# A change to a kernel

A Trainium2 kernel in Tile. Each change is traced through the code before it is run; then its result is given, and at the end why.

## The inputs

The reference program's inputs, by name, type and shape:

~~~text
L0_attn_x: float32 [8, 512, 128]
L0_attn_proj_mat: float32 [8, 128]
L0_attn_Wq: float32 [128, 128]
L0_attn_bq: float32 [128]
L0_attn_Wk: float32 [128, 128]
L0_attn_bk: float32 [128]
L0_attn_Wv: float32 [128, 128]
L0_attn_bv: float32 [128]
L0_attn_Wo: float32 [128, 128]
L0_attn_bo: float32 [128]
L0_ffn_W1: float32 [8, 128, 512]
L0_ffn_b1: float32 [8, 512]
L0_ffn_W2: float32 [8, 512, 128]
L0_ffn_b2: float32 [8, 128]
L0_ffn_Wr: float32 [128, 8]
L0_ffn_br: float32 [8]
~~~

## The kernel

This version passes the check below. Parts that the changes do not touch are left out, as marked.

~~~python
import math
from contextlib import ExitStack
import concourse.bass as bass
import concourse.tile as tile
from concourse import mybir
from concourse.ap import dram_disjoint_views
from concourse.masks import make_identity
from concourse._compat import with_exitstack
F32 = mybir.dt.float32
I32 = mybir.dt.int32
AF = mybir.ActivationFunctionType
ALU = mybir.AluOpType
AX = mybir.AxisListType
ROUND = 12582912.0
# ... lines 15 to 17 left out
def kernel_body(
    ctx: ExitStack,
    tc: tile.TileContext,
    x: bass.AP,
    proj: bass.AP,
    Wq: bass.AP,
    bq: bass.AP,
    Wk: bass.AP,
    bk: bass.AP,
    Wv: bass.AP,
    bv: bass.AP,
    Wo: bass.AP,
    bo: bass.AP,
    W1: bass.AP,
    b1: bass.AP,
    W2: bass.AP,
    b2: bass.AP,
    Wr: bass.AP,
    br: bass.AP,
    out: bass.AP,
):
    nc = tc.nc
    B, L, D = x.shape
    P = 128
    DH, M = proj.shape
    H = D // DH
    NC = L // P
    E, _, FF = W1.shape
    NF = FF // P
# ... lines 47 to 56 left out
                return ins
            return call
    pe, act, dve, pool = (InOrder(e) for e in (nc.tensor, nc.scalar, nc.vector, nc.gpsimd))
    const = ctx.enter_context(tc.tile_pool(name="const", bufs=1))
    io = ctx.enter_context(tc.tile_pool(name="io", bufs=2))
    seq = ctx.enter_context(tc.tile_pool(name="seq", bufs=1))
# ... lines 63 to 69 stand in the diff
    ps_f = ctx.enter_context(tc.tile_pool(name="ps_f", bufs=3, space=bass.MemoryType.PSUM))
    phase_banks = ExitStack()
    ps_p = phase_banks.enter_context(
        tc.tile_pool(name="ps_p", bufs=1, space=bass.MemoryType.PSUM)
    )
    def mm(*args, **kwargs):
        pe.matmul(*args, **kwargs)
# ... lines 77 to 80 left out
    def fbank(name):
        return ps_f.tile([P, 512], F32, tag="f", name=name)
    def act_copy(dst, src):
        act.activation(dst, src, AF.Identity)
    xs = {}
    def load_x(b):
        t = io.tile([P, NC, D], F32, tag="x", name=f"x_{b}", bufs=3)
# ... lines 88 to 90 left out
    wnat = const.tile([P, 4, D], F32, name="wnat")
    for i, w in enumerate((Wq, Wk, Wv, Wo)):
        nc.scalar.dma_start(out=wnat[:, i, :], in_=w)
    ident = const.tile([P, P], F32, name="ident")
    make_identity(nc, ident)
    def column(value, name):
        t = const.tile([P, 1], F32, name=name)
        nc.gpsimd.memset(t, value)
        return t
    magic = column(ROUND, "magic")
    halfpi = column(math.pi / 2, "halfpi")
# ... lines 102 to 106 left out
    euler = column(math.e, "euler")
    low = column(-3e38, "low")
    def small_wide(t):
        return t.to_broadcast([P, NC])
    mask = const.tile([P, NJ], F32, name="mask")
    nc.vector.tensor_reduce(
        mask, ident.rearrange("p (g j d) -> p j g d", j=NJ, d=DH), AX.XY, ALU.add
    )
    prep = const.tile([P, M], F32, name="prep")
    for h in range(H):
        nc.sync.dma_start(out=prep[DH * h : DH * (h + 1), :], in_=proj)
    pbd = const.tile([P, NJ * M], F32, name="pbd")
    nc.vector.tensor_tensor(
        pbd.rearrange("p (j m) -> p j m", m=M),
        prep.unsqueeze(1).to_broadcast([P, NJ, M]),
        mask.unsqueeze(2).to_broadcast([P, NJ, M]),
        ALU.mult,
    )
    cmask = const.tile([P, NJ, D], F32, name="cmask")
    nc.gpsimd.memset(cmask, 0.0)
    for j in range(NJ):
        nc.gpsimd.memset(
            cmask[:, j, :].rearrange("p (g j d) -> p g j d", j=NJ, d=DH)[:, :, j, :], 1.0
        )
    NB = E * NF
    brow = const.tile([NB + 2, P], F32, name="brow")
# ... lines 133 to 140 stand in the diff
    nc.gpsimd.dma_start(out=bob, in_=bo.partition_broadcast(P))
    brb = const.tile([P, E], F32, name="brb")
    nc.gpsimd.dma_start(out=brb, in_=br.partition_broadcast(P))
    wr = const.tile([P, E], F32, name="wr")
    nc.gpsimd.dma_start(out=wr, in_=Wr)
    b2s = const.tile([E, D], F32, name="b2s")
    nc.gpsimd.dma_start(out=b2s, in_=b2)
    desc = const.tile([P, NC, E], F32, name="desc")
# ... lines 149 to 175 stand in the diff
    nc.gpsimd.memset(ones, 1.0)
    ltri = const.tile([P, P], F32, name="ltri")
# ... lines 178 to 195 stand in the diff
    wT = const.tile([P, 4, D], F32, name="wT")
    dve.tensor_copy(wT.rearrange("p i d -> p (i d)"), wps)
    bps = fbank("bps")
    tr(bps[:, 0 : NB + 2], brow, ident[: NB + 2, : NB + 2])
    bcol = const.tile([P, NB + 2], F32, name="bcol")
    dve.tensor_copy(bcol, bps[:, 0 : NB + 2])
    scale = 1.0 / (2.0 * math.pi * math.sqrt(DH))
    bqk = const.tile([P, 2], F32, name="bqk")
    dve.tensor_scalar(bqk, bcol[:, NB : NB + 2], scale, None, ALU.mult)
    bdiag = const.tile([P, NF, E * E], F32, name="bdiag")
    nc.gpsimd.memset(bdiag, 0.0)
# ... lines 207 to 224 stand in the diff
    def shifts():
        sps = fbank("sps")
        for e in range(E):
            wst = stage(slice(e, e + 1), f"wsh_{e}")
            for c in range(NF):
                mm(
                    sps[0:E, 0:D],
                    bdiag[:, c, ts(e, E)],
                    wst[:, FF + D * c : FF + D * (c + 1)],
                    start=(e == 0 and c == 0),
                    stop=(e == E - 1 and c == NF - 1),
                )
            yield
        dve.tensor_tensor(shift, sps[0:E, 0:D], b2s, ALU.add)
# ... lines 239 to 243 left out
    def front_dve(p, r):
        dve.scalar_tensor_tensor(
            r, r, ROUND, p.rearrange("p g n -> p (g n)"), ALU.subtract, ALU.subtract
        )
    def absolute(r, name):
        f = feat.tile([P, 2, NG * 512], F32, tag="f", name="f" + name)
        dve.tensor_scalar(
            f[:, 1, :].bitcast(I32), r.bitcast(I32), 0x7FFFFFFF, None, ALU.bitwise_and
        )
        return f
    def stats(z, mv, chunks):
        st = small.tile([P, NC, 6], F32, tag="st", name="st", bufs=4)
# ... lines 256 to 258 left out
    def inverse(mv, eng):
        ve = small.tile([P, NC], F32, tag="ve", name="ve")
        pool.tensor_tensor(ve, mv[:, :, 1], small_wide(eps), ALU.add)
        rs = small.tile([P, NC], F32, tag="rs", name="rs")
        pool.tensor_tensor(rs, ve, small_wide(mhalf), ALU.pow)
        nw = small.tile([P, NC], F32, tag="nw", name="nw")
        eng.tensor_tensor(nw, rs, rs, ALU.mult)
        eng.tensor_tensor(nw, nw, ve, ALU.mult)
        eng.tensor_scalar(nw, nw, mhalf, onehalf, ALU.mult, ALU.add)
        eng.tensor_tensor(rs, rs, nw, ALU.mult)
        nb = small.tile([P, NC], F32, tag="nb", name="nb")
        eng.tensor_tensor(nb, mv[:, :, 0], rs, ALU.mult)
        eng.tensor_tensor(nb, nb, small_wide(mone), ALU.mult)
        return rs, nb
    def normalize(dst, z, rs, nb, eng):
        for c in range(NC):
            if eng is dve and c % 2:
# ... lines 276 to 279 left out
                continue
# ... lines 281 to 283 left out
    class Sequence:
# ... lines 285 to 356 left out
        def phases(self, i):
            p = ps_p.tile([P, NG, 512], F32, tag="p", name=f"p{'kq'[i >= NC]}_{self.b}_{i}")
            for g in range(NG):
                r0 = 32 * g
# ... lines 361 to 366 left out
        def products(self, i, cs, f):
            if i < NC:
                if i == 0 and cs == 0:
                    self.kvT = abank(f"kvT_{self.b}")
                for j in range(NJ):
                    for g in range(NG):
                        r0 = 32 * g
# ... lines 374 to 381 left out
            else:
# ... lines 383 to 385 left out
                for g in range(NG):
                    r0 = 32 * g
# ... lines 388 to 394 left out
        def v_kvT(self):
            self.kvs = seq.tile([P, 2 * M], F32, tag="kvs", name=f"kvs_{self.b}")
            dve.tensor_scalar(self.kvs, self.kvT[:, 0 : 2 * M], 1.0 / M, None, ALU.mult)
        def p_kv(self):
            self.kps = fbank(f"kvps_{self.b}")
            for cs in range(2):
                tr(self.kps[:, ts(cs)], self.kvs[:, ts(cs)], ident)
        def v_kv(self):
            self.kv = seq.tile([P, 2, NJ, D], F32, tag="kv", name=f"kv_{self.b}")
            dve.tensor_tensor(
# ... lines 405 to 407 left out
                .unsqueeze(2)
                .to_broadcast([P, 2, NJ, D]),
                cmask.unsqueeze(1).to_broadcast([P, 2, NJ, D]),
                ALU.mult,
            )
        def v_aT(self):
            self.aT = seq.tile([P, L], F32, tag="aT", name=f"aT_{self.b}")
            act_copy(self.aT, self.oT)
        def p_z(self):
            self.zps = fbank(f"zps_{self.b}")
            for c in range(NC):
                mm(self.zps[:, ts(c)], self.aT[:, ts(c)], wT[:, 3, :], start=True, stop=True)
        def v_z(self):
            self.z = seq.tile([P, NC, D], F32, tag="z", name=f"z_{self.b}")
            dve.tensor_tensor(
                self.z, self.zps.rearrange("p (c d) -> p c d", d=D), self.xb, ALU.add
            )
            self.mv = small.tile([P, NC, 2], F32, tag="mv", name=f"mv_{self.b}")
            stats(self.z, self.mv, range(NC))
        def v_y(self):
            rs, nb = inverse(self.mv, self.side)
            self.y = keep.tile([P, NC, D], F32, tag="y", name=f"y_{self.b}", bufs=3)
            normalize(self.y, self.z, rs, nb, self.side)
        def p_yT(self):
            self.yps = fbank(f"yT_ps_{self.b}")
            for c in range(NC):
                tr(self.yps[:, ts(c)], self.y[:, c, :], ident)
        def v_yT(self):
            self.yT = seq.tile([P, L], F32, tag="yT", name=f"yT_{self.b}")
            act_copy(self.yT, self.yps)
        def p_route(self):
            self.lps = fbank(f"lps_{self.b}")
            for c in range(NC):
                mm(
                    self.lps[:, E * c : E * (c + 1)], self.yT[:, ts(c)], wr,
                    start=True, stop=True,
                )
        def v_route(self):
            shape = [P, NC, E]
            lg = small.tile(shape, F32, tag="lg", name=f"lg_{self.b}")
            dve.tensor_tensor(
                lg,
                self.lps[:, 0 : NC * E].rearrange("p (c e) -> p c e", e=E),
                brb.unsqueeze(1).to_broadcast(shape),
# ... lines 452 to 459 stand in the diff
                return a.unsqueeze(2).to_broadcast(shape)
            m = small.tile([P, NC], F32, tag=f"m{n}", name=f"m{n}_{self.b}")
            dve.tensor_reduce(m, src, AX.X, ALU.max)
            q = small.tile(shape, F32, tag=f"q{n}", name=f"q{n}_{self.b}")
            dve.tensor_tensor(q, src, wide(m), ALU.is_equal)
# ... lines 465 to 473 stand in the diff
            def wide(a):
                return a.unsqueeze(2).to_broadcast(shape)
            def stile(tag):
# ... lines 477 to 494 stand in the diff
                )
            self.g.members.append(self)
            self.w = keep.tile([P, 2, NC], F32, tag="w", name=f"w_{b}")
            d = col("d")
            pool.tensor_tensor(d, m2, m1, ALU.subtract)
            pool.tensor_tensor(d, small_wide(euler), d, ALU.pow)
            s = col("sum")
            pool.tensor_tensor(s, d, small_wide(one), ALU.add)
            pool.tensor_tensor(self.w[:, 0, :], s, small_wide(mone), ALU.pow)
            pool.tensor_tensor(self.w[:, 1, :], d, self.w[:, 0, :], ALU.mult)
            self.ww = stile("ww")
            pool.tensor_tensor(self.ww, oh1, wide(self.w[:, 0, :]), ALU.mult)
            ow = stile("ow")
            pool.tensor_tensor(ow, oh2, wide(self.w[:, 1, :]), ALU.mult)
            pool.tensor_tensor(self.ww, self.ww, ow, ALU.add)
        def p_rank(self):
            n = NC * E
            self.rps = fbank(f"rps_{self.b}")
            mm(
                self.rps[:, 0:n], ltri, self.chosen.rearrange("p c e -> p (c e)"),
                start=True, stop=False,
            )
            mm(
                self.rps[:, 0:n], ones, self.before[:, 0:NC, :].rearrange("p c e -> p (c e)"),
                start=False, stop=True,
            )
# ... lines 521 to 532 stand in the diff
                tr(self.tps[0:E, ts(c)], self.ww[:, c, :], ident)
        def v_wT(self):
            self.wTt = seq.tile([E, L], F32, tag="wTt", name=f"wTt_{self.b}")
            act_copy(self.wTt, self.tps[0:E, :])
        def p_acc(self):
            self.cps = fbank(f"cps_{self.b}")
            for c in range(NC):
                mm(self.cps[:, ts(c)], self.wTt[:, ts(c)], shift, start=True, stop=True)
        def v_acc(self):
            self.acc = keep.tile([P, NC, D], F32, tag="acc", name=f"acc_{self.b}")
            dve.tensor_tensor(
                self.acc, self.cps.rearrange("p (c d) -> p c d", d=D), self.y, ALU.add
            )
        def finish(self, F):
            self.side = dve if self.b == B - 1 else pool
            at(F, "e3", self.v_aT)
            at(F, "b3", self.p_z)
            at(F + 1, "e1", self.v_z)
            at(F + 1, "e2", self.v_y)
            if self.b == B - 1:
                at(F + 1, "b2", self.p_yT)
                at(F + 1, "e3", self.v_yT)
                at(F + 1, "b3", self.p_route)
                at(F + 2, "e1", self.v_route)
# ... lines 557 to 562 stand in the diff
                at(F + 3, "e1", self.v_acc)
                return
            at(F + 2, "b2", self.p_yT)
            at(F + 2, "e3", self.v_yT)
            at(F + 2, "b3", self.p_route)
            at(F + 3, "e1", self.v_route)
# ... lines 569 to 593 stand in the diff
                    dve.scalar_tensor_tensor(
                        self.acc[:, c, :], self.got[k][:, c, :], self.w[:, k, c : c + 1],
                        self.acc[:, c, :], ALU.mult, ALU.add,
                    )
# ... lines 598 to 620 stand in the diff
            rs, nb = inverse(mv, dve)
            normalize(o, self.acc, rs, nb, dve)
            nc.sync.dma_start(out=out[self.b].rearrange("(p c) d -> p c d", c=NC), in_=o)
        def v_out(self):
            self.mv = small.tile([P, NC, 2], F32, tag="mv", name=f"mvo_{self.b}")
            stats(self.acc, self.mv, range(NC))
        def store(self):
            rs, nb = inverse(self.mv, self.side)
            o = io.tile([P, NC, D], F32, tag="o", name=f"o_{self.b}")
            normalize(o, self.acc, rs, nb, self.side)
            nc.sync.dma_start(out=out[self.b].rearrange("(p c) d -> p c d", c=NC), in_=o)
    class Group:
# ... lines 633 to 743 stand in the diff
                tr(self.yps[k][:, ts(i)], self.yg[k][:, i, :], ident)
            del self.yg[k]
            used["load"] += 1
            feed()
        def v_blocks(self):
            for k, ps in list(self.yps.items()):
                n = P * min(4, NT[self.i] - 4 * k)
                self.yT[k] = slots.tile([P, 4 * P], F32, tag="yTg", name=f"yTg_{self.i}_{k}")
                dve.tensor_copy(self.yT[k][:, 0:n], ps[:, 0:n])
                del self.yps[k]
        def p_hidden(self, bank=None):
            t = self.next
            self.next += 1
            if bank is None:
                bank = fbank(f"hps_{self.i}_{t}")
            w = self.w.pop(t)
            for c in range(NF):
                mm(bank[:, ts(c)], w[:, ts(c)], self.yT[t // 4][:, ts(t % 4)], start=True, stop=True)
            used["weights"] += 1
            feed()
            self.hidden.append((t, w, bank))
        def v_maxes(self):
            for t, w, bank in self.hidden:
                hT = slots.tile([P, NF, P], F32, tag="hT", name=f"hT_{self.i}_{t}")
# ... lines 768 to 774 stand in the diff
            self.hidden = []
        def p_answers(self):
            for t, w, bank, hT in self.maxed:
                for c in range(NF):
                    mm(
                        bank[:, 0:D],
                        hT[:, c, :],
                        w[:, FF + D * c : FF + D * (c + 1)],
                        start=(c == 0),
                        stop=(c == NF - 1),
                    )
                self.answered.append((t, bank))
# ... lines 787 to 814 stand in the diff
    loads = [(g, k) for g in all_groups for k in range((NT[g.i] + 3) // 4)]
    stages = [(g, t) for g in all_groups for t in range(NT[g.i])]
    used = {"load": 0, "weights": 0}
    begun = {"load": 0, "weights": 0}
    def feed():
# ... lines 820 to 826 stand in the diff
    waiting = []
    credit = 0.0
    def experts_vector():
        for g in list(waiting):
            g.v_answers()
            g.v_maxes()
            g.v_blocks()
    def experts_tensor(slot):
# ... lines 835 to 850 stand in the diff
        nonlocal prev, older
        p = s.phases(i) if s else None
        r = front_act(p, f"_{s.b}_{i}") if s else None
        experts_vector()
        run("e1")
        f1 = absolute(prev[2], f"_{prev[0].b}_{prev[1]}") if prev else None
        experts_tensor("b1")
        run("b1")
        experts_vector()
        run("e2")
        if older:
            older[0].products(older[1], 0, older[2])
        if prev:
            act.activation(f1[:, 0, :], prev[2], AF.Sin, scale=-TWO_PI)
        if s:
            front_dve(p, r)
        experts_tensor("b2")
        run("b2")
        if older:
            older[0].products(older[1], 1, older[2])
        experts_vector()
        run("e3")
        if prev:
            act.activation(f1[:, 1, :], f1[:, 1, :], AF.Sin, bias=halfpi, scale=-TWO_PI)
        experts_tensor("b3")
        run("b3")
        older = (prev[0], prev[1], f1) if prev else None
        prev = (s, i, r) if s else None
# ... lines 879 to 884 stand in the diff
        if b + 1 < B:
            seqs[b + 1].prepare(s0 + NC)
        at(s0 + NC + 1, "e3", s.v_kvT)
        at(s0 + NC + 1, "b3", s.p_kv)
        at(s0 + NC + 2, "e1", s.v_kv)
        s.finish(s0 + NS + 1)
        for i in range(NS):
            now = s0 + i
# ... lines 893 to 933 stand in the diff
    return slice(i * size, (i + 1) * size)
_INS = [
    "L0_attn_x", "L0_attn_proj_mat", "L0_attn_Wq", "L0_attn_bq", "L0_attn_Wk", "L0_attn_bk",
    "L0_attn_Wv", "L0_attn_bv", "L0_attn_Wo", "L0_attn_bo", "L0_ffn_W1", "L0_ffn_b1",
    "L0_ffn_W2", "L0_ffn_b2", "L0_ffn_Wr", "L0_ffn_br",
]
_OUTS = [((8, 512, 128), "float32")]
def kernel(**inputs):
# ... lines 942 to 948 left out
    for name in _INS:
        a = _np.ascontiguousarray(inputs[name])
        arrays[f"in_{name}_dram"] = a
        args.append(nc.dram_tensor(f"in_{name}_dram", a.shape, _mybir.dt.from_np(a.dtype), kind="ExternalInput").ap())
    for i, (shape, dtype) in enumerate(_OUTS):
        dt = _mybir.dt.from_np(_np.dtype(dtype))
        args.append(nc.dram_tensor(f"out_{i}_dram", shape, dt, kind="ExternalOutput").ap())
# ... lines 956 to 958 left out
    got = tuple(r.results[0][f"out_{i}_dram"] for i in range(len(_OUTS)))
    return got[0]
~~~

## The check

Each version is built for the chip and then run in the instruction-level simulator with its race detector on. The run must end, and the outputs must be finite and agree with the reference within bounds. A version can fail by a data race, a semaphore race, a deadlock, NaN or inf, wrong values, a read of memory that it has not written, or a refusal by the build. The simulator fills memory that was never written with NaN and refuses most reads of bytes that still belong to an earlier tile. Tile gives a tile its slot at its first write; tiles of one tag take their slots in the order in which the code first writes them, while other ready work may be reordered; a deadlock over slots is found when the kernel is built.

## Change 1, to the kernel above

~~~diff
--- before.py
+++ after.py
@@ -63,7 +63,7 @@
     small = ctx.enter_context(tc.tile_pool(name="small", bufs=2))
     feat = ctx.enter_context(tc.tile_pool(name="feat", bufs=2))
     wpool = ctx.enter_context(tc.tile_pool(name="wpool", bufs=4))
-    keep = ctx.enter_context(tc.tile_pool(name="keep", bufs=5))
+    keep = ctx.enter_context(tc.tile_pool(name="keep", bufs=B))
     slots = ctx.enter_context(tc.tile_pool(name="slots", bufs=3))
     groups = ctx.enter_context(tc.tile_pool(name="groups", bufs=3))
     ps_a = ctx.enter_context(tc.tile_pool(name="ps_a", bufs=1, space=bass.MemoryType.PSUM))
@@ -133,8 +133,6 @@
     nc.scalar.dma_start(out=brow[0:NB, :], in_=b1.rearrange("e (c f) -> (e c) f", f=P))
     nc.scalar.dma_start(out=brow[NB : NB + 1, :], in_=bq.unsqueeze(0))
     nc.scalar.dma_start(out=brow[NB + 1 : NB + 2, :], in_=bk.unsqueeze(0))
-    b1s = const.tile([E, FF], F32, name="b1s")
-    nc.scalar.dma_start(out=b1s, in_=b1)
     bvb = const.tile([P, D], F32, name="bvb")
     nc.gpsimd.dma_start(out=bvb, in_=bv.partition_broadcast(P))
     bob = const.tile([P, D], F32, name="bob")
@@ -149,27 +147,31 @@
     for e in range(E):
         nc.gpsimd.memset(desc[:, :, e : e + 1], float(E - e))
     load_x(1)
-    wcat = tc.dram_tile([E, P, FF + NF * D], F32, name="wcat")
+    WN = FF + NF * D
+    wcat = tc.dram_tile([E, P, WN + NF], F32, name="wcat")
     for e in range(E):
         nc.sync.dma_start(out=wcat[e, :, 0:FF], in_=W1[e])
         nc.sync.dma_start(
-            out=wcat[e, :, FF:].rearrange("p (c d) -> p c d", d=D),
+            out=wcat[e, :, FF:WN].rearrange("p (c d) -> p c d", d=D),
             in_=W2[e].rearrange("(c p) d -> p c d", p=P),
         )
     load_x(2)
     gstart = [sum(GROUPS[:i]) for i in range(len(GROUPS))]
     NT = [NC * 2 * n + E - 1 for n in GROUPS]
-    zero = const.tile([P, 4 * D], F32, name="zero")
+    full = [NC * n for n in GROUPS]
+    pages = [f * (E - 1) + t for f, t in zip(full, NT)]
+    assert L % P == 0
+    zero = const.tile([P, 8 * D], F32, name="zero")
     nc.gpsimd.memset(zero, 0.0)
-    ys_d, os_d = [], []
-    for i, n in enumerate(NT):
-        ys_d.append(tc.dram_tile([n * P, D], F32, name=f"ys_{i}"))
-        os_d.append(tc.dram_tile([n * P, D], F32, name=f"os_{i}"))
-    def clear(i):
-        for t0 in range(0, NT[i], 4):
-            k = min(4, NT[i] - t0)
+    ys_d = [tc.dram_tile([n * P, D], F32, name=f"ys_{i}") for i, n in enumerate(pages)]
+    views = [dram_disjoint_views(d, 2 * NC * n + t) for d, n, t in zip(ys_d, GROUPS, NT)]
+    def clear(i, e):
+        n = full[i] if e + 1 < E else NT[i]
+        for t0 in range(0, n, 8):
+            k = min(8, n - t0)
+            r0 = P * (full[i] * e + t0)
             nc.sync.dma_start(
-                out=ys_d[i][t0 * P : (t0 + k) * P, :].rearrange("(p k) d -> p (k d)", k=k),
+                out=ys_d[i][r0 : r0 + k * P, :].rearrange("(p k) d -> p (k d)", k=k),
                 in_=zero[:, 0 : k * D],
             )
     ones = const.tile([P, P], F32, name="ones")
@@ -178,18 +180,18 @@
     nc.gpsimd.affine_select(
         ltri, ones, pattern=[[1, P]], compare_op=ALU.is_gt, fill=0.0, base=0, channel_multiplier=-1
     )
-    upto = const.tile([P, E, E], F32, name="upto")
-    nc.gpsimd.memset(upto, 0.0)
+    below = const.tile([P, E + 1, E], F32, name="below")
+    nc.gpsimd.memset(below, 0.0)
     for e in range(E):
-        nc.gpsimd.memset(upto[:, e, 0 : e + 1], 1.0)
+        nc.gpsimd.memset(below[:, e + 1, 0 : e + 1], 1.0)
+    page0 = const.tile([P, len(GROUPS), E], F32, name="page0")
+    for i in range(len(GROUPS)):
+        for e in range(E):
+            nc.gpsimd.memset(page0[:, i, e : e + 1], float(full[i] * e))
     ramp_i = const.tile([P, max(NT)], I32, name="ramp_i")
     nc.gpsimd.iota(ramp_i, pattern=[[1, max(NT)]], base=0, channel_multiplier=0)
     ramp = const.tile([P, max(NT)], F32, name="ramp")
     nc.gpsimd.tensor_copy(ramp, ramp_i)
-    own_i = const.tile([P, 1], I32, name="own_i")
-    nc.gpsimd.iota(own_i, pattern=[[0, 1]], base=0, channel_multiplier=1)
-    own = const.tile([P, 1], F32, name="own")
-    nc.gpsimd.tensor_copy(own, own_i)
     wps = fbank("wps")
     for i in range(4):
         tr(wps[:, ts(i)], wnat[:, i, :], ident)
@@ -207,18 +209,28 @@
     nc.vector.tensor_copy(
         bdiag[:, :, :: E + 1], bcol[:, 0:NB].rearrange("p (e c) -> p c e", c=NF)
     )
-    nb1s = const.tile([E, FF], F32, name="nb1s")
-    nc.vector.tensor_scalar(nb1s, b1s, -1.0, None, ALU.mult)
+    nb1c = const.tile([P, NB], F32, name="nb1c")
+    nc.vector.tensor_scalar(nb1c, bcol[:, 0:NB], -1.0, None, ALU.mult)
+    nc.sync.dma_start(
+        out=wcat[:, :, WN:].rearrange("e p c -> p e c"),
+        in_=nb1c.rearrange("p (e c) -> p e c", c=NF),
+    )
     tasks = {}
     now = 0
     def at(step, slot, fn):
         assert (step, SLOTS.index(slot)) >= (now, 0), (step, slot)
         tasks.setdefault((step, slot), []).append(fn)
+    def spread(step, slot, fns):
+        i = SLOTS.index(slot)
+        for fn in fns:
+            at(step + i // len(SLOTS), SLOTS[i % len(SLOTS)], fn)
+            i += 1
+        return step + i // len(SLOTS)
     def run(slot):
         for fn in tasks.pop((now, slot), ()):
             fn()
     def stage(index, name):
-        t = wpool.tile([P, FF + NF * D], F32, tag="w", name=name)
+        t = wpool.tile([P, WN + NF], F32, tag="w", name=name)
         nc.sync.dma_start(out=t, in_=wcat[index].rearrange("o p n -> (o p) n"))
         return t
     shift = const.tile([E, D], F32, name="shift")
@@ -452,8 +464,8 @@
                 ALU.add,
             )
             self.lg = lg
-            self.m1, oh1 = self.first_max(lg, 1)
-            self.oh = (oh1,)
+            self.oh = small.tile([P, 2, NC, E], F32, tag="oh", name=f"oh_{self.b}")
+            self.m1 = self.first_max(lg, 1)
         def first_max(self, src, n):
             shape = [P, NC, E]
             def wide(a):
@@ -465,9 +477,8 @@
             dve.tensor_tensor(q, q, desc, ALU.mult)
             qm = small.tile([P, NC], F32, tag=f"qm{n}", name=f"qm{n}_{self.b}")
             dve.tensor_reduce(qm, q, AX.X, ALU.max)
-            oh = self.g.rows("oh", 2)[:, n - 1, self.c0 : self.c0 + NC, :]
-            dve.tensor_tensor(oh, q, wide(qm), ALU.is_equal)
-            return m, oh
+            dve.tensor_tensor(self.oh[:, n - 1, :, :], q, wide(qm), ALU.is_equal)
+            return m
         def v_second(self):
             b, eng = self.b, self.side
             shape = [P, NC, E]
@@ -477,18 +488,17 @@
                 return small.tile(shape, F32, tag=tag, name=f"{tag}_{b}")
             def col(tag):
                 return small.tile([P, NC], F32, tag=tag, name=f"{tag}_{b}")
-            (oh1,), m1 = self.oh, self.m1
+            m1, oh1, oh2 = self.m1, self.oh[:, 0, :, :], self.oh[:, 1, :, :]
             l2 = stile("l2")
             dve.scalar_tensor_tensor(l2, oh1, -3e38, self.lg, ALU.mult, ALU.add)
-            m2, oh2 = self.first_max(l2, 2)
-            self.oh = (oh1, oh2)
+            m2 = self.first_max(l2, 2)
             self.chosen = small.tile(shape, F32, tag="chosen", name=f"chosen_{b}")
             eng.tensor_tensor(self.chosen, oh1, oh2, ALU.add)
             self.before = small.tile([P, NC + 1, E], F32, tag="before", name=f"before_{b}")
             if self.g.members:
                 eng.tensor_copy(self.before[:, 0, :], self.g.members[-1].before[:, NC, :])
             else:
-                eng.memset(self.before[:, 0, :], 0.0)
+                eng.tensor_copy(self.before[:, 0, :], page0[:, self.g.i, :])
             for c in range(NC):
                 eng.tensor_tensor(
                     self.before[:, c + 1, :], self.before[:, c, :], self.chosen[:, c, :], ALU.add
@@ -521,12 +531,28 @@
             mm(self.rps[:, n : n + E], ones, self.before[:, NC, :], start=True, stop=True)
         def v_rank(self):
             n = NC * E
-            dve.tensor_copy(
-                self.g.rows("rank", 1)[:, 0, self.c0 : self.c0 + NC, :],
-                self.rps[:, 0:n].rearrange("p (c e) -> p c e", e=E),
-            )
-            if self.last:
-                self.g.places(self.rps[:, n : n + E])
+            mine = small.tile([P, 2, NC, E], F32, tag="mine", name=f"mine_{self.b}")
+            dve.tensor_tensor(
+                mine,
+                self.rps[:, 0:n]
+                .rearrange("p (c e) -> p c e", e=E)
+                .unsqueeze(1)
+                .to_broadcast([P, 2, NC, E]),
+                self.oh,
+                ALU.mult,
+            )
+            slot = small.tile([P, 2, NC], F32, tag="slot", name=f"slot_{self.b}")
+            dve.tensor_reduce(slot, mine, AX.X, ALU.add)
+            self.slot = keep.tile([P, 2, NC], I32, tag="slot_i", name=f"slot_i_{self.b}")
+            dve.tensor_copy(self.slot, slot)
+            self.g.v_full(self.rps[:, n : n + E])
+        def scatter(self, k, c):
+            pool.indirect_dma_start(
+                views[self.g.i].pop(),
+                bass.IndirectOffsetOnAxis(ap=self.slot[:, k, c : c + 1], axis=0),
+                self.y[:, c, :],
+                None,
+            )
         def p_wT(self):
             self.tps = fbank(f"tps_{self.b}")
             for c in range(NC):
@@ -557,6 +583,11 @@
                 at(F + 2, "e1", self.v_second)
                 at(F + 2, "b1", self.p_rank)
                 at(F + 2, "e2", self.v_rank)
+                for k in range(2):
+                    for c in range(NC):
+                        at(F + 2, "e2", lambda k=k, c=c: self.scatter(k, c))
+                at(F + 2, "e2", self.g.v_pages)
+                at(F + 2, "e2", self.g.ready)
                 at(F + 2, "b2", self.p_wT)
                 at(F + 2, "e3", self.v_wT)
                 at(F + 2, "b3", self.p_acc)
@@ -569,25 +600,25 @@
             at(F + 3, "e2", self.v_second)
             at(F + 3, "b3", self.p_rank)
             at(F + 4, "e1", self.v_rank)
+            spread(F + 4, "e2", [lambda k=k, c=c: self.scatter(k, c) for c in range(NC) for k in range(2)])
+            at(F + 4, "e3", self.g.v_pages)
+            at(F + 5, "b2", self.g.ready)
             at(F + 4, "b2", self.p_wT)
             at(F + 4, "e3", self.v_wT)
             at(F + 5, "b1", self.p_acc)
             at(F + 5, "e2", self.v_acc)
-        def fetch(self):
-            os = os_d[self.g.i]
-            self.got = []
-            for k in range(2):
-                got = keep.tile([P, NC, D], F32, tag="got", name=f"got_{self.b}_{k}", bufs=4)
-                for c in range(NC):
-                    pool.indirect_dma_start(
-                        got[:, c, :],
-                        None,
-                        os,
-                        bass.IndirectOffsetOnAxis(
-                            ap=self.g.slot[:, k, self.c0 + c : self.c0 + c + 1], axis=0
-                        ),
-                    )
-                self.got.append(got)
+        def fetch(self, k, c):
+            if (k, c) == (0, 0):
+                self.got = [
+                    keep.tile([P, NC, D], F32, tag="got", name=f"got_{self.b}_{i}", bufs=4)
+                    for i in range(2)
+                ]
+            pool.indirect_dma_start(
+                self.got[k][:, c, :],
+                None,
+                ys_d[self.g.i],
+                bass.IndirectOffsetOnAxis(ap=self.slot[:, k, c : c + 1], axis=0),
+            )
         def combine(self):
             for k in range(2):
                 for c in range(NC):
@@ -598,23 +629,12 @@
         def end(self):
             mv = small.tile([P, NC, 2], F32, tag="mv", name=f"mvo_{self.b}")
             o = io.tile([P, NC, D], F32, tag="o", name=f"o_{self.b}")
-            got = [
-                keep.tile([P, NC, D], F32, tag="got", name=f"got_{self.b}_{k}", bufs=4)
-                for k in range(2)
-            ]
-            for c in range(NC):
-                n = self.c0 + c
-                for k in range(2):
-                    pool.indirect_dma_start(
-                        got[k][:, c, :],
-                        None,
-                        os_d[self.g.i],
-                        bass.IndirectOffsetOnAxis(ap=self.g.slot[:, k, n : n + 1], axis=0),
-                    )
+            for k, c in ((0, 0), (1, 0), (0, 1), (1, 1), (0, 2), (1, 2), (0, 3), (1, 3)):
+                self.fetch(k, c)
             for c in range(NC):
                 for k in range(2):
                     dve.scalar_tensor_tensor(
-                        self.acc[:, c, :], got[k][:, c, :], self.w[:, k, c : c + 1],
+                        self.acc[:, c, :], self.got[k][:, c, :], self.w[:, k, c : c + 1],
                         self.acc[:, c, :], ALU.mult, ALU.add,
                     )
                 stats(self.acc, mv, [c])
@@ -633,111 +653,125 @@
         def __init__(self, i):
             self.i = i
             self.members = []
-            self.kept = {}
-            self.dispatched = False
+            self.known = 0
+            self.batches = []
             self.next = 0
             self.hidden, self.maxed, self.answered = [], [], []
             self.yg, self.yps, self.yT, self.w = {}, {}, {}, {}
+            n = GROUPS[i]
+            self.fills = self.tile([P, n + 1, E], "fills")
+            self.order = self.tile([P, n, E + 1], "order")
+            self.shift = self.tile([P, n * E + 1], "shift")
+            self.steps = self.tile([P, n, E], "steps")
+            self.page = self.tile([P, NT[i]], "page_i", I32)
+            self.expert = self.tile([P, NT[i]], "expert_i", I32)
         def tile(self, shape, tag, dtype=F32):
-            return groups.tile(shape, dtype, tag=tag, name=f"{tag}_{self.i}")
-        def rows(self, tag, k):
-            if tag not in self.kept:
-                shape = [P, k, NC * max(GROUPS), E]
-                self.kept[tag] = groups.tile(shape, F32, tag=tag, name=f"{tag}_{self.i}")
-            return self.kept[tag]
-        def places(self, count):
-            C = NC * len(self.members)
-            tiles = self.tile([P, E], "tiles")
-            dve.tensor_scalar(tiles, count, 1.0 / P, 0.49609375, ALU.mult, ALU.add)
-            dve.tensor_scalar(tiles, tiles, ROUND, ROUND, ALU.add, ALU.subtract)
-            run_ = self.tile([P, E, E], "run")
-            dve.tensor_tensor(run_, tiles.unsqueeze(1).to_broadcast([P, E, E]), upto, ALU.mult)
-            self.end = self.tile([P, E], "end")
-            dve.tensor_reduce(self.end, run_, AX.X, ALU.add)
-            first = self.tile([P, E], "first")
-            dve.tensor_tensor(first, self.end, tiles, ALU.subtract)
-            dve.tensor_scalar(first, first, float(P), None, ALU.mult)
-            place = self.tile([P, NC * max(GROUPS), E], "place")[:, 0:C, :]
+            return groups.tile(shape, dtype, tag=f"{tag}{self.i}", name=f"{tag}_{self.i}", bufs=1)
+        def v_full(self, free):
+            s = len(self.members) - 1
+            last = s + 1 == GROUPS[self.i]
+            if s == 0:
+                dve.tensor_copy(self.fills[:, 0, :], page0[:, self.i, :])
+                dve.memset(self.shift[:, 0:1], 0.0)
+            fill = self.fills[:, s + 1, :]
+            half = 0.49609375
+            dve.tensor_scalar(fill, free, 1.0 / P, half if last else -half, ALU.mult, ALU.add)
+            dve.tensor_scalar(fill, fill, ROUND, ROUND, ALU.add, ALU.subtract)
+            new = small.tile([P, E], F32, tag="new", name=f"new_{self.i}_{s}")
+            dve.tensor_tensor(new, fill, self.fills[:, s, :], ALU.subtract)
+            run_ = small.tile([P, E + 1, E], F32, tag="run", name=f"run_{self.i}_{s}")
             dve.tensor_tensor(
-                place,
-                self.rows("rank", 1)[:, 0, 0:C, :],
-                first.unsqueeze(1).to_broadcast([P, C, E]),
-                ALU.add,
-            )
-            mine = self.tile([P, 2, NC * max(GROUPS), E], "mine")[:, :, 0:C, :]
+                run_, new.unsqueeze(1).to_broadcast([P, E + 1, E]), below, ALU.mult
+            )
+            order = self.order[:, s, :]
+            dve.tensor_reduce(order, run_, AX.X, ALU.add)
+            if s:
+                dve.tensor_scalar(order, order, self.order[:, s - 1, E : E + 1], None, ALU.add)
+            j = s * E
             dve.tensor_tensor(
-                mine,
-                place.unsqueeze(1).to_broadcast([P, 2, C, E]),
-                self.rows("oh", 2)[:, :, 0:C, :],
-                ALU.mult,
-            )
-            slot = self.tile([P, 2, NC * max(GROUPS)], "slot")[:, :, 0:C]
-            dve.tensor_reduce(slot, mine, AX.X, ALU.add)
-            self.slot = self.tile([P, 2, NC * max(GROUPS)], "slot_i", I32)
-            dve.tensor_copy(self.slot[:, :, 0:C], slot)
-            views = dram_disjoint_views(ys_d[self.i], 2 * C)
-            for m in self.members:
-                for k in range(2):
-                    for c in range(NC):
-                        n = m.c0 + c
-                        pool.indirect_dma_start(
-                            views.pop(),
-                            bass.IndirectOffsetOnAxis(ap=self.slot[:, k, n : n + 1], axis=0),
-                            m.y[:, c, :],
-                            None,
-                        )
-            i = SLOTS.index("e3" if self.members[-1].b == B - 1 else "e2")
-            at(now, SLOTS[i], self.v_experts)
-            at(now, "b3", self.p_bias)
-            at(now + 1, "e1", self.v_bias)
-        def v_experts(self):
-            T = NT[self.i]
-            over = self.tile([P, T, E], "over")
+                self.shift[:, j + 1 : j + 1 + E], self.fills[:, s, :], order[:, 0:E], ALU.subtract
+            )
             dve.tensor_tensor(
-                over,
-                self.end.unsqueeze(1).to_broadcast([P, T, E]),
-                ramp[:, 0:T].unsqueeze(2).to_broadcast([P, T, E]),
+                self.steps[:, s, :],
+                self.shift[:, j + 1 : j + 1 + E],
+                self.shift[:, j : j + E],
+                ALU.subtract,
+            )
+        def v_pages(self):
+            s = len(self.members) - 1
+            last = s + 1 == GROUPS[self.i]
+            t0, t1 = self.known, NT[self.i] if last else 2 * NC * s
+            if t0 == t1:
+                return
+            T = t1 - t0
+            a = max(s - 1, 0)
+            shape = [P, T, s + 1 - a, E]
+            ramp_ = ramp[:, t0:t1]
+            past = small.tile(shape, F32, tag=f"past{T}", name=f"past_{self.i}_{s}", bufs=1)
+            dve.tensor_tensor(
+                past,
+                self.order[:, a : s + 1, 0:E].unsqueeze(1).to_broadcast(shape),
+                ramp_.unsqueeze(2).unsqueeze(3).to_broadcast(shape),
                 ALU.is_le,
             )
-            expert = self.tile([P, T], "expert")
-            dve.tensor_reduce(expert, over, AX.X, ALU.add)
-            dve.tensor_scalar(expert, expert, float(E - 1), None, ALU.min)
-            self.expert = self.tile([P, T], "expert_i", I32)
-            dve.tensor_copy(self.expert, expert)
-            self.sel = self.tile([E, T], "sel")
-            dve.tensor_scalar(self.sel, expert[0:E, :], own[0:E, :], None, ALU.is_equal)
-            self.dispatched = True
+            dve.tensor_tensor(
+                past, past, self.steps[:, a : s + 1, :].unsqueeze(1).to_broadcast(shape), ALU.mult
+            )
+            page = small.tile([P, T], F32, tag=f"page{T}", name=f"page_{self.i}_{s}")
+            dve.tensor_reduce(page, past, AX.XY, ALU.add)
+            dve.scalar_tensor_tensor(
+                page, page, self.shift[:, a * E : a * E + 1], ramp_, ALU.add, ALU.add
+            )
+            dve.tensor_copy(self.page[:, t0:t1], page)
+            n = full[self.i]
+            dve.tensor_scalar(page, page, 1.0 / n, 0.5 - 0.5 / n, ALU.mult, ALU.subtract)
+            dve.tensor_scalar(page, page, ROUND, ROUND, ALU.add, ALU.subtract)
+            dve.tensor_scalar(page, page, float(E - 1), None, ALU.min)
+            dve.tensor_copy(self.expert[:, t0:t1], page)
+        def ready(self):
+            s = len(self.members) - 1
+            last = s + 1 == GROUPS[self.i]
+            t1 = NT[self.i] if last else 2 * NC * s
+            if t1 == self.known:
+                return
+            if not self.known:
+                waiting.append(self)
+            if self.i + 1 == len(GROUPS):
+                start = math.inf
+            else:
+                start = now + LAG
+            self.batches.append((self.known, t1, start))
+            self.known = t1
             feed()
-            self.start = now + LAG if self.i + 1 < len(GROUPS) else math.inf
-            waiting.append(self)
-        def p_bias(self):
-            T = NT[self.i]
-            self.nps = fbank(f"nps_{self.i}")
-            for c in range(NF):
-                mm(self.nps[:, T * c : T * (c + 1)], nb1s[:, ts(c)], self.sel, start=True, stop=True)
-        def v_bias(self):
-            T = NT[self.i]
-            self.nb1 = groups.tile([P, T, NF], F32, tag="nb1", name=f"nb1_{self.i}")
-            dve.tensor_copy(
-                self.nb1, self.nps[:, 0 : NF * T].rearrange("p (c t) -> p t c", t=T)
-            )
-        def weights(self, t):
-            e = nc.values_load(
-                self.expert[0:1, t : t + 1],
+        def start(self, t):
+            for t0, t1, step in self.batches:
+                if t0 <= t < t1:
+                    return step
+            return math.inf
+        def number(self, table, t, top):
+            return nc.values_load(
+                table[0:1, t : t + 1],
                 engines=[mybir.EngineType.SP],
                 min_val=0,
-                max_val=E - 1,
-                skip_runtime_bounds_check_because="a count of experts, at most E - 1 by the minimum",
-            )
+                max_val=top,
+                skip_runtime_bounds_check_because="a count of pages or experts, bounded by the lists",
+            )
+        def weights(self, t):
+            e = self.number(self.expert, t, E - 1)
             self.w[t] = stage(bass.ds(e, 1), f"wst_{self.i}_{t}")
+        def at_page(self, dram, t):
+            n = self.number(self.page, t, pages[self.i] - 1)
+            return dram.rearrange("(n p) d -> n p d", p=P)[bass.ds(n, 1)].rearrange(
+                "o p d -> (o p) d"
+            )
         def load(self, k):
             t0 = 4 * k
             n = min(4, NT[self.i] - t0)
             self.yg[k] = slots.tile([P, 4, D], F32, tag="yg", name=f"yg_{self.i}_{k}", bufs=2)
-            nc.sync.dma_start(
-                out=self.yg[k][:, 0:n, :],
-                in_=ys_d[self.i][t0 * P : (t0 + n) * P, :].rearrange("(k p) d -> p k d", p=P),
-            )
+            for i in range(n):
+                nc.sync.dma_start(
+                    out=self.yg[k][:, i, :], in_=self.at_page(ys_d[self.i], t0 + i)
+                )
         def p_block(self, k):
             self.yps[k] = fbank(f"gps_{self.i}_{k}")
             for i in range(min(4, NT[self.i] - 4 * k)):
@@ -768,7 +802,7 @@
                 dve.tensor_tensor(
                     hT,
                     bank.rearrange("p (c n) -> p c n", n=P),
-                    self.nb1[:, t, :].unsqueeze(2).to_broadcast([P, NF, P]),
+                    w[:, WN:].unsqueeze(2).to_broadcast([P, NF, P]),
                     ALU.max,
                 )
                 self.maxed.append((t, w, bank, hT))
@@ -787,28 +821,23 @@
             self.maxed = []
         def v_answers(self):
             for t, bank in self.answered:
-                t0 = t - t % 4
-                k = min(4, NT[self.i] - t0)
-                if t == t0:
-                    self.og = slots.tile([P, 4, D], F32, tag="og", name=f"og_{self.i}_{t}", bufs=2)
-                act_copy(self.og[:, t - t0, :], bank[:, 0:D])
-                if t == t0 + k - 1:
-                    nc.sync.dma_start(
-                        out=os_d[self.i][t0 * P : (t0 + k) * P, :].rearrange(
-                            "(k p) d -> p k d", p=P
-                        ),
-                        in_=self.og[:, 0:k, :],
-                    )
+                og = slots.tile([P, D], F32, tag="og", name=f"og_{self.i}_{t}", bufs=4)
+                act_copy(og, bank[:, 0:D])
+                nc.sync.dma_start(out=self.at_page(views[self.i].pop(), t), in_=og)
                 if t == NT[self.i] - 1:
                     waiting.remove(self)
-                    if self.i + 1 == len(GROUPS):
-                        continue
-                    for i, m in enumerate(self.members):
-                        at(now + 1 + 2 * i, "e1", m.fetch)
-                        at(now + 3 + 2 * i, "e3", m.combine)
-                        at(now + 4 + 2 * i, "e1", m.v_out)
-                        at(now + 4 + 2 * i, "e3", m.store)
+                    if self.i + 1 < len(GROUPS):
+                        self.collect()
             self.answered = []
+        def collect(self):
+            step = now + 1
+            for m in self.members:
+                step = spread(
+                    step, "e1", [lambda m=m, k=k, c=c: m.fetch(k, c) for k in range(2) for c in range(NC)]
+                ) + 1
+                at(step + 1, "e3", m.combine)
+                at(step + 2, "e1", m.v_out)
+                at(step + 2, "e3", m.store)
     all_groups = [Group(i) for i in range(len(GROUPS))]
     def group_of(b):
         return all_groups[max(i for i, s in enumerate(gstart) if s <= b)]
@@ -820,7 +849,7 @@
         for kind, todo, ahead in (("load", loads, 2), ("weights", stages, 3)):
             while begun[kind] < min(len(todo), used[kind] + ahead):
                 g, n = todo[begun[kind]]
-                if not g.dispatched:
+                if g.known <= (4 * n if kind == "load" else n):
                     break
                 getattr(g, kind)(n)
                 begun[kind] += 1
@@ -835,16 +864,24 @@
         nonlocal credit
         for g in list(waiting):
             done = g.next == NT[g.i]
-            if slot != "b2" and not done and now >= g.start and g.next // 4 in g.yT:
+            start = math.inf if done else g.start(g.next)
+            if slot != "b2" and now >= start and g.next // 4 in g.yT:
                 if credit >= 1.0:
                     credit -= 1.0
                     g.p_hidden()
             g.p_answers()
             if not done:
                 k = g.next // 4
-                if now >= g.start - 1 and k not in g.yT and k not in g.yps:
+                start = g.start(g.next)
+                if now >= start - 1 and k not in g.yT and k not in g.yps:
                     g.p_block(k)
-                elif g.next % 4 == 3 and k + 1 not in g.yT and k + 1 not in g.yps and k + 1 in g.yg:
+                elif (
+                    g.next % 4 == 3
+                    and now >= g.start(g.next + 1) - 1
+                    and k + 1 not in g.yT
+                    and k + 1 not in g.yps
+                    and k + 1 in g.yg
+                ):
                     g.p_block(k + 1)
                 break
     def body(s, i):
@@ -879,6 +916,7 @@
     prev = older = None
     ahead = shifts()
     seqs = [Sequence(b) for b in range(B)]
+    clears = [(i, e) for i in range(len(GROUPS)) for e in range(E)]
     seqs[0].prepare_now()
     for b, s in enumerate(seqs):
         s0 = NS * b
@@ -893,41 +931,54 @@
             if b == 0 and i >= NC + 2:
                 for _ in range(5):
                     next(ahead, None)
-            if b == 1 and i < len(GROUPS):
-                clear(i)
-            credit = min(2.0, credit + RATE)
+            if clears and s0 + i >= 2 and (b > 0 or i < NC + 2):
+                clear(*clears.pop(0))
+            g = waiting[0] if waiting else None
+            credit = min(2.0, credit + (RATE if g and g.known == NT[g.i] else 1.0))
             body(s, i)
     now += 1
-    while tasks or waiting:
-        if not prev and not older and len(waiting) == 1 and waiting[0] is all_groups[-1]:
-            break
+    while prev or older:
         credit = 2.0
         body(None, 0)
         now += 1
-    g = all_groups[-1]
     phase_banks.close()
     ps_t = ctx.enter_context(tc.tile_pool(name="ps_t", bufs=4, space=bass.MemoryType.PSUM))
-    for t in range(NT[g.i]):
-        if t % 4 == 0:
-            g.p_block(t // 4)
-            for slot in SLOTS:
-                run(slot)
-            now += 1
+    turn = 0
+    def next_slot():
+        nonlocal now, turn
+        run(SLOTS[turn])
+        turn = (turn + 1) % len(SLOTS)
+        now += turn == 0
+    for g in all_groups:
+        if g.next == NT[g.i]:
+            continue
+        while g.next < NT[g.i]:
+            while g.known <= g.next:
+                next_slot()
+            k = g.next // 4
+            if k not in g.yT and k not in g.yps:
+                g.p_block(k)
+            next_slot()
+            g.v_answers()
+            g.v_maxes()
             g.v_blocks()
-        g.p_hidden(ps_t.tile([P, 512], F32, tag="t", name=f"tail_{t}"))
-        g.p_answers()
-        g.v_answers()
-        g.v_maxes()
-    g.p_answers()
-    g.v_answers()
+            g.p_hidden(ps_t.tile([P, 512], F32, tag="t", name=f"tail_{g.i}_{g.next}"))
+            g.p_answers()
+        while g.hidden or g.maxed or g.answered:
+            next_slot()
+            g.v_answers()
+            g.v_maxes()
+            g.p_answers()
+    while turn:
+        next_slot()
     while tasks:
         for slot in SLOTS:
             run(slot)
         now += 1
     for m in g.members:
         m.end()
-GROUPS = (2, 2, 2, 1, 1)
-LAG = 3
+GROUPS = (4, 3, 1)
+LAG = 2
 RATE = 1.5
 SLOTS = ("e1", "b1", "e2", "b2", "e3", "b3")
 def ts(i, size=128):
~~~

### Trace

1. Hunks in order.
   - `keep` goes from 5 to B=8 slots, and `b1s` goes.
   - `wcat` gains NF columns.
   - `os_d` goes. `ys_d[i]` grows to `pages[i]` pages, with views made at the start, and `clear(i, e)` works per expert with an 8-page `zero`.
   - `upto` and `own` become `below` and `page0`. `nb1c` is stored into `wcat`, and `spread` is new.
   - `oh` becomes a `small` tile per sequence, and `before` starts from `page0`.
   - `v_rank` computes `slot_i` and calls `v_full`. Scatters, fetches and `end` are per (k, c).
   - Group keeps `fills`, `order`, `shift`, `steps`, `page` and `expert`. Loads and answers address a page by register, and answers overwrite `ys_d`.
   - The feed guard, start rule, clears, tail, GROUPS=(4,3,1) and LAG=2 change.

2. Sizes. L=512 gives NC=4. The bank split with n=P gives NF=4. `E, _, FF = W1.shape` gives E=8. `NT` = 39, 31, 15; `full` = 16, 12, 4; `pages` = 16*7+39=151, 115, 43. An expert receives a token at most once, so a group gives it at most 512n rows, which is 4n pages, exactly its region.

3. Is the row base right? `before[:, 0, :]` holds `full*e` on all 128 partitions, and the `ones` matmul sums them to 128*full*e. `ltri` adds the strict rank. The result stays below 19328, exact in fp32. `mine` multiplies by `self.oh`, written by `first_max` for n=1 and n=2 before `v_rank`. Both inputs have shape [P,2,4,8], and only `rps` is in PSUM. The rows are right.

4. Do the roundings give floor and ceiling? A remainder k/128 minus 63.5/128 lies between -0.496 and 0.496, which is floor. With plus, k=0 stays 0 and k=1 gives 0.504, so 1, which is ceiling. Closed by `half = 0.49609375`.

5. Can a page be announced before it is full? After s+1 members there are 8(s+1)*128 rows, and at most 8*127=1016 lie in partial pages. So more than 8s pages are full, against `t1 = 2 * NC * s`. Trips for group 0: s=0 none, s=1 0..7, s=2 8..15, s=3 16..38. The last total is at most 32+7=39. This closes for E up to 8.

6. Page formula. `below[:, e+1, 0:e+1]` makes `order[e]` the sum of `new` below e, and `order[E]` the total, added on at the next s. `shift[j+1+e]` is fills minus order, and `steps` are its differences. The sum restricted to a=s-1 starts from `shift[:, a*E]`, the last shift of step a-1, and `order[a][0]` is at most 8(s-1)=t0. All omitted terms are therefore in the base. Ties take the later entry. For t past the total, the page stays in the last expert's region, whose local index is at most t < NT. `min_val` and `top` hold.

7. Expert from page: page/n - 0.5 + 0.5/n. For n=16 and r=0 this is e-0.469; for r=15, e+0.469. Both round to e, and the minimum E-1 covers the long last region.

8. Uninitialised rows? Clears take 16=8+8, 12=8+4 or 4 pages, and NT for e=E-1, so every page is covered. With NS=8, clears run at steps 2..5 and then 8 onward; group 0's eight end at step 11. Its first scatter is at F+4=13. Groups 1 and 2 finish clearing by step 27, before their scatters at 45 and 67.

9. Are scatters all issued before `ready`? `spread(F+4, "e2")` places eight at e2, b2, e3, b3, e1, b1, e2, b2. The last falls in (F+5, b2), appended before `ready` there. For b=7, `v_rank`, scatters, `v_pages` and `ready` share e2 in that order.

10. Can an answer overwrite something live? Views: 8n scatters plus NT answers, all popped, equal to `2 * NC * n + t`. Answer t writes page t after the chain load, transpose, hidden, answer. Later scatters go beyond `fills`, hence outside announced pages. Loads and fetches read the base `ys_d`, ordered against every view as the tracker treats a base access. The views are now made before the clears; the printed lines do not show how the helper orders a base write issued after their creation. The Trainium skill does say two DMAs are unordered without a completion wait, so the orderings rest on that helper.

11. Bias. `bcol` column e*4+c holds b1[e, 128c+p]; `nb1c` negates it and goes to `wcat[e, p, WN+c]` before any `stage`. `v_maxes` reads `w[:, WN:]` beside one PSUM input, which is legal for the Vector engine.

12. Slots. A weight stage t+3 is issued in `p_hidden(t)` and needs answers t-1, which come next and need no later sync DMA. `yg` has 2 slots against ahead 2, freed by transposes already issued. `got` has 4: member m fetches from S and combines at S+3 e3; member m+2 first writes at S+4. `y` has 3 slots, and its last readers are at F+5, 4 steps after its write. `og` frees by its own store. No cycle.

13. Main loop and tail. Group 0 is fully known at 38, starts 23 pages at 40 and ends near 56. Group 1 gets 8 pages at 54, the rest at 62, and carries most into the tail at now=66. `yg[k]` and `w[t]` exist because `ready` and each use call `feed`. `known` is a multiple of 8 or NT, so a 4-page load is never half known. Group 1 calls `collect` from the tail with steps above `now`; later `next_slot` or `while tasks` runs them. Group 2 waits in `while g.known <= g.next` until 67 e2. `g` is then the last group for `end`.

14. Binding. `self.g.v_pages` is evaluated in `finish`; where `self.g` is set is in left-out lines. `past` has four dimensions with XY reduction; scalars are [P,1] fp32. `keep` growth is mainly three 2 KiB `acc` slots; no total can be formed.

15. Forecast: a pass. The riskiest new access is the in-place answer store through `views[self.i].pop()` beside later scatters. It closes on the floor in `v_full` together with `t1 = 2 * NC * s`. The remaining doubt is a DRAM race around views made before the clears.

Verdict before the run: it passes the check (chance of passing: 72 in 100).

### Result

The version passed the check. It also gave the right result on a Trainium2 chip.

## Why change 1 passed

A near version deadlocked:

~~~text
DeadlockException: Deadlock detected!
Tile w_5_4146 (needed by I-4152, InstTensorTensor from kernel.py::55) is waiting for a slot of tag 'w' of pool 'keep' (bufs=5); all of that tag's slots are held by w_0_858, w_1_1320, w_2_1963, w_3_2642, w_4_3406.
Tile slot_i_5_4240 (needed by I-4241, InstTensorCopy from kernel.py::55) is waiting for a slot of tag 'slot_i' of pool 'keep' (bufs=5); all of that tag's slots are held by slot_i_0_934, slot_i_1_1395, slot_i_2_2047, slot_i_3_2726, slot_i_4_3500.
If the tiles on a line above must be live at the same time, raise bufs= for their tag or give some of them another tag.
  line 1009, in kernel: with _tile.TileContext(nc) as tc:
~~~

From that version to this one (the hunks that bear on the fault; 9 others are left out):

~~~diff
--- before.py
+++ after.py
@@ -64,5 +64,5 @@
     feat = ctx.enter_context(tc.tile_pool(name="feat", bufs=2))
     wpool = ctx.enter_context(tc.tile_pool(name="wpool", bufs=4))
-    keep = ctx.enter_context(tc.tile_pool(name="keep", bufs=5))
+    keep = ctx.enter_context(tc.tile_pool(name="keep", bufs=B))
     slots = ctx.enter_context(tc.tile_pool(name="slots", bufs=3))
     groups = ctx.enter_context(tc.tile_pool(name="groups", bufs=3))
~~~

The easiest place to break was `keep`. A member's `w` and `slot_i` live from routing until `fetch` and `combine`, and `collect` queues those only after the group's last answer. Group 0 has four members, is fully known at step 38 and starts its last 23 pages at 40. At `RATE` 1.5 they end near step 56. Before that, member 4 has taken a fifth slot, and member 5 writes `w` at F+3=52 and `slot_i` at F+4=53.

With five slots those first writes wait for `w_0` and `slot_i_0`. Their readers, `self.w[:, k, c : c + 1]` in `combine` and `self.slot[:, k, c : c + 1]` in `fetch`, come later in the order kept by the `InOrder` queues `dve` and `pool`. That closes a cycle. The message names this pair of tags with exactly members 0 to 4 as holders. The step estimate comes from the code.

`keep` with `bufs=B` gives eight slots for eight sequences, so neither tag is ever reused. The nine other hunks between the two versions are not printed; they are left out as not bearing on the fault. The deciding rule, a slot taken at first write while all are held, comes from the message and the check's text. The older kernel kept five slots with groups of at most two, which combined earlier, and its `slot_i` was a `groups` tile.

The trace in hindsight. The forecast was right. Steps 3 to 9 decided it for values: row bases, roundings, page announcements and clear order all recount correctly. One sentence of step 13 is false: group 2 does not wait in `while g.known <= g.next` until 67 e2. Group 1 has at most 12 of its 31 pages issued by step 66 (8 known pages, then at most two pages in each of steps 64 and 65). The tail calls `next_slot` once for each of the 19 or more left, and the ninth call already runs 67 e2. Group 2 is thus known before its turn, and the verdict is not affected. The gap is step 12: it walks `w` stages in `wpool`, then `yg`, `got`, `y` and `og`, but not `keep`'s `w`, `slot_i` or `acc`, whose lifetimes span the group. Step 14 treats `bufs=B` only as space. Step 13 had the needed figure, group 0 ending near 56. Step 10 rested on the left-out behaviour of `dram_disjoint_views`; the pass settles the simulator's side of that doubt, and the chip run gave the right result once. Step 14 also left open where `self.g` is set; the pass shows only that it is set before `finish` reads it.

To carry over. When groups of sequences grow, count for each per-sequence tag how many members write it before the first member's last reader is issued on the in-order queues, and compare that with its `bufs`.
